# A change to a kernel

A Trainium2 kernel in raw Bass. Each change is traced through the code before it is run; then its result is given, and at the end why.

## The inputs

From the reference program:

~~~python
kernel_name = 'mk_perceiver_d1_seqx_r8_231b06'
~~~

The reference program's inputs, by name, type and shape:

~~~text
x: float32 [64, 64, 128]
ctx_1024: float32 [64, 128, 128]
mask_SxS2_bk1: bool [64, 128]
L0_xattn_Wq: float32 [128, 128]
L0_xattn_Wk: float32 [128, 128]
L0_xattn_Wv: float32 [128, 128]
L0_xattn_wq_h: float32 [128, 8]
L0_xattn_bq_h: float32 [8]
L0_xattn_wk_h: float32 [128, 8]
L0_xattn_bk_h: float32 [8]
L0_xattn_wv_h: float32 [128, 8]
L0_xattn_bv_h: float32 [8]
L0_xattn_Wo: float32 [128, 128]
L0_attn_Wq: float32 [128, 128]
L0_attn_bq: float32 [128]
L0_attn_Wk: float32 [2, 128, 128]
L0_attn_bk: float32 [2, 128]
L0_attn_Wv: float32 [2, 128, 128]
L0_attn_bv: float32 [2, 128]
L0_attn_Wo: float32 [128, 128]
L0_attn_bo: float32 [128]
L0_attn_ln_g: float32 [128]
L0_attn_ln_b: float32 [128]
L0_ffn_ln1_g: float32 [128]
L0_ffn_ln1_b: float32 [128]
L0_ffn_Wqkv: float32 [128, 384]
L0_ffn_Wproj: float32 [128, 128]
L0_ffn_ln2_g: float32 [128]
L0_ffn_ln2_b: float32 [128]
L0_ffn_Wgate: float32 [128, 8]
L0_ffn_W1: float32 [8, 128, 512]
L0_ffn_b1: float32 [8, 512]
L0_ffn_W2: float32 [8, 512, 128]
L0_ffn_b2: float32 [8, 128]
~~~

## The kernel

This version passes the check below. Parts that the changes do not touch are left out, as marked.

~~~python
from contextlib import ExitStack
import concourse.bass as bass
from concourse import mybir
ALU = mybir.AluOpType
ACT = mybir.ActivationFunctionType
F32 = mybir.dt.float32
BF16 = mybir.dt.bfloat16
U32 = mybir.dt.uint32
U8 = mybir.dt.uint8
X = mybir.AxisListType.X
P = 128
D = 128
B, S = 64, 64
KEYS = 128
H, HD = 16, 8
HH = H // 2
HH_DVE = 5
E, CAP = 8, 1024
FF = 512
FC = FF // P
U = 4
GROUPS = B * S // (U * P)
TB = 2
GB = U * TB
EPS = 1e-5
LN_STEPS = 2 * U + 1
SCALE = float(HD) ** -0.5
SLOTS = E * CAP
ZERO_STORES = 4
KV_BANK = (0, 1, 2, 0)
STATE_BANK = ((2, 0), (1, 0))
VW = HD + 1
C_IDENT = 0
C_COS = C_IDENT + P
C_SIN = C_COS + HD // 2
C_NSIN = C_SIN + HD // 2
C_BLOCK = C_NSIN + HD // 2
C_HEAD = C_BLOCK + D
C_RANK = C_HEAD + HH
C_EOFF = C_RANK + E
C_WIDTH = C_EOFF + E
L_IDENT = 0
L_TRI = L_IDENT + P
L_ONES = L_TRI + P
L_CAUSAL = L_ONES + P
L_WIDTH = L_CAUSAL + HH * S
def build_program(nc, t, out):
    xs = nc.dram_tensor("expert_in", [SLOTS, D], F32, kind="Internal").ap()
    ys = nc.dram_tensor("expert_out", [SLOTS, D], F32, kind="Internal").ap()
    x_groups = t["x"].rearrange("(g u w) s d -> g (w s) u d", u=U, w=TB)
    out_groups = out.rearrange("(g u w) s d -> g (w s) u d", u=U, w=TB)
    ctx_groups = t["ctx_1024"].rearrange("(g b) k d -> g k b d", b=GB)
    xs_rows = xs.rearrange("(e p r) d -> e p r d", e=E, p=P)
    ys_rows = ys.rearrange("(e p r) d -> e p r d", e=E, p=P)
    w1_rows = t["w1"]
    w2_rows = t["w2"].rearrange("e (c p) d -> e p c d", p=P)
    with ExitStack() as ctx:
        def sb(name, shape, dt=F32):
            return ctx.enter_context(nc.sbuf_tensor(name, shape, dt))
        names = """const_in weights_in zero_done prep prep_mm prep_cast presets prepared x_in ctx_in
            ln0 z0 z0T_mm ctxT_mm z0T ctxT q0_mm k0_mm v0_mm q0 k0 v0 s0_mm s0_step nmax0 p0 p0T_mm p0T o0_mm o0 y0_mm
            rsum0 x1 ln1 z1 z1T_mm z1T q1_mm q1 kv_mm kv state_mm state_half state o1_mm ln2 n1 n1T_mm n1T y1_mm x1c x2
            ln3 h h_T_mm hT qk_mm qk v_mm vx rope_a rope_b qkr qkT_mm qT kT kx kx_act
            s_mm smax ssub probs pT_mm pT pv_mm rsum attn attnT_mm attnT proj_mm z2 xp ln4 h2n h2g h2 h2T_mm h2T
            logit_mm route shift expd selected pos_mm slots scattered resid saved d_done
            w_in0 w_in1 rows_in0 rows_in1 tok_mm tok hid_mm hid exp_mm expert_out expert_stored
            root0 root1 root2 root3 root4 idx gathered0 gathered1 gather_free partial result result_stored""".split()
        s = {n: ctx.enter_context(nc.semaphore(n)) for n in names}
        cf = sb("const_f32", [P, C_WIDTH])
        cl = sb("const_bf16", [P, L_WIDTH], BF16)
        cl_f32 = sb("const_low_f32", [P, L_WIDTH])
        ident = cf[:, C_IDENT:C_IDENT + P]
# ... lines 73 to 76 left out
        head_mask = cf[:, C_HEAD:C_HEAD + HH]
        rank = cf[:, C_RANK:C_RANK + E]
        eoff = cf[:, C_EOFF:C_EOFF + E]
        ident_l = cl[:, L_IDENT:L_IDENT + P]
        tri_l = cl[:, L_TRI:L_TRI + P]
        ones_l = cl[:, L_ONES:L_ONES + P]
        causal_l = cl[:, L_CAUSAL:L_CAUSAL + HH * S]
# ... lines 84 to 108 left out
        g2 = sb("g2", [P, D])
        b2ln = sb("b2ln", [P, D])
        wgate = sb("wgate", [P, E])
        b1c = sb("b1c", [P, E * FC])
        b2 = sb("b2", [P, E, D])
        zeros = sb("zeros", [P, 2048])
        x_sb = sb("x_sb", [P, U, D])
        ctx_sb = sb("ctx_sb", [P, GB, D])
        ln_parts = sb("ln_parts", [P, 5, U, 6])
# ... lines 118 to 123 left out
        ctxT = sb("ctxT", [P, GB * KEYS])
# ... lines 125 to 128 left out
        smax0 = sb("smax0", [P, U])
        nmax0 = sb("nmax0", [P, U])
# ... lines 131 to 139 left out
        half_state = sb("half_state", [P, 2, TB, 2, D])
        state = sb("state", [P, 2, TB, 2, D])
        z2 = sb("z2", [P, U, D])
        h = sb("h", [P, U, D])
        hT = sb("hT", [P, U * P])
        qk = sb("qk", [P, U, 2 * D])
        rope_a = sb("rope_a", [P, U, 2 * D])
        rope_b = sb("rope_b", [P, U, 2 * D])
        qkr = sb("qkr", [P, U, 2 * D])
        vx = sb("vx", [P, GB, H // 2, 2, VW])
        qblk = sb("qblk", [P, U, 2, P])
# ... lines 151 to 153 left out
        probs = sb("probs", [P, 2, H * S])
        pT = sb("pT", [P, 2, H // 2, P])
        rsum = sb("rsum", [P, U, H])
        attn = sb("attn", [P, U, D])
        attnT = sb("attnT", [P, U * P])
        xp = sb("xp", [P, U, D])
        h2 = sb("h2", [P, U, D])
        h2T = sb("h2T", [P, U * P])
        lg = sb("lg", [P, 2, U, E])
        first = sb("first", [P, 2, U])
# ... lines 164 to 175 left out
        slot = sb("slot", [P, 6, 2, U])
        scatter_idx = sb("scatter_idx", [P, 2, U], U32)
        resid = sb("resid", [P, GROUPS, U, D])
        slots_all = sb("slots_all", [P, GROUPS, 2, U], U32)
        moments_all = sb("moments_all", [P, GROUPS, 2, U])
        gates_all = sb("gates_all", [P, GROUPS, 2, U])
        w1_sb = [sb(f"w1_sb{n}", [P, FF]) for n in range(2)]
        w2_sb = [sb(f"w2_sb{n}", [P, FC, D]) for n in range(2)]
        rows = [b[:, :, :].rearrange("p u (r d) -> p (u r) d", r=2) for b in (rope_a, rope_b)]
        tokT = sb("tokT", [P, 2, 512])
        hid = kx[:, :, :, :, :].rearrange("p (c v) h j k -> p c (v h) (j k)", c=2)
        y_sb = [kv[:, 2 * n:2 * n + 2, :].rearrange("p u (r d) -> p (u r) d", r=4) for n in range(2)]
        gather_idx = [sb(f"gather_idx{n}", [P, 2, U], U32) for n in range(2)]
        gathered = [b[:, :, :].rearrange("p (k v) (r d) -> p k (v r) d", k=2, r=2) for b in (qk, qkr)]
        bank = [ctx.enter_context(nc.psum_tensor(f"bank{n}", [P, 512], F32)) for n in range(8)]
        block = ctx.enter_context(nc.Block())
        def wait_apart(eng, sem, count):
            count = eng.compute_val(count)
            eng.wait_ge(s["weights_in"], 16 * len(LOADS))
            eng.wait_ge(sem, count)
        def wait_past(eng, sem, count):
            if not (isinstance(count, int) and count <= 0):
                eng.wait_ge(sem, count)
        def of_group(kept, g):
            return kept[:, bass.ds(g, 1), :, :].rearrange("p g a b -> p (g a) b")
        def pipeline(eng, iteration):
            iteration(0, None, None)
            iteration(1, 0, None)
            with eng.Fori(0, GROUPS - 2) as g:
                iteration(g + 2, g + 1, g)
            iteration(None, GROUPS - 1, GROUPS - 2)
            iteration(None, None, GROUPS - 1)
        def run(step, g, *more):
            if g is not None:
                step(g, *more)
        def over_tiles(ap, width):
            return ap.unsqueeze(1).broadcast_to([P, U, width])
        def per_tile(b):
            return b[:, :].rearrange("p (u n) -> p u n", u=U)
        LOADS = [(cf[:, :], t["const_f32"]), (cl_f32[:, :], t["const_low"]),
# ... lines 216 to 225 left out
        def _(sp):
            for dst, src in LOADS:
                sp.dma_start(dst, src).then_inc(s["weights_in"], 16)
            sp.dma_start(ctx_sb[:, :, :], ctx_groups[0]).then_inc(s["ctx_in"], 16)
            sp.dma_start(x_sb[:, :, :], x_groups[0]).then_inc(s["x_in"], 16)
            with sp.Fori(0, GROUPS - 1) as g:
                sp.wait_ge(s["ctxT_mm"], (g + 1) * 2)
                sp.dma_start(ctx_sb[:, :, :], ctx_groups[bass.ds(g + 1, 1)].rearrange("a k b d -> (a k) b d"))\
                    .then_inc(s["ctx_in"], 16)
                sp.wait_ge(s["x1"], (g + 1) * U)
                sp.dma_start(x_sb[:, :, :], x_groups[bass.ds(g + 1, 1)].rearrange("a k b d -> (a k) b d"))\
                    .then_inc(s["x_in"], 16)
            def load_expert(e, n, wait_rows=False):
                w_in, rows_in = (s["w_in0"], s["w_in1"])[n], (s["rows_in0"], s["rows_in1"])[n]
                sp.dma_start(w1_sb[n][:, :], w1_rows[bass.ds(e, 1)].rearrange("a p f -> (a p) f"))\
                    .then_inc(w_in, 16)
                sp.dma_start(w2_sb[n][:, :, :], w2_rows[bass.ds(e, 1)].rearrange("a p c d -> (a p) c d"))\
                    .then_inc(w_in, 16)
                sp.dma_start(rows[n], xs_rows[bass.ds(e, 1)].rearrange("a p r d -> (a p) r d"))\
                    .then_inc(rows_in, 16)
            def store_expert(e, n):
                sp.wait_ge(s["expert_out"], (e + 1) * 2)
                sp.dma_start(ys_rows[bass.ds(e, 1)].rearrange("a p r d -> (a p) r d"), y_sb[n])\
                    .then_inc(s["expert_stored"], 16)
                sp.wait_ge(s["expert_stored"], (e + 1) * 16)
            sp.wait_ge(s["scattered"], (GROUPS * U * 2 + ZERO_STORES) * 16)
            for n in range(2):
                load_expert(n, n)
            with sp.Fori(0, E // 2 - 1) as i:
                for n in range(2):
                    store_expert(i * 2 + n, n)
                    load_expert(i * 2 + (n + 2), n)
            for n in range(2):
                store_expert(E - 2 + n, n)
            with sp.Fori(0, GROUPS) as g:
                sp.wait_ge(s["result"], (g + 1) * U)
                sp.dma_start(out_groups[bass.ds(g, 1)].rearrange("a p u d -> (a p) u d"),
                             resid[:, bass.ds(g, 1), :, :].rearrange("p a u d -> p (a u) d"))\
                    .then_inc(s["result_stored"], 16)
            sp.wait_ge(s["result_stored"], GROUPS * 16)
        @block.gpsimd
        def _(pool):
            pool.memset(zeros[:, :], 0.0).then_inc(s["zero_done"], 1)
            pool.wait_ge(s["zero_done"], 1)
            for n in range(ZERO_STORES):
                pool.dma_start(xs.rearrange("(n p r) d -> n p (r d)", n=ZERO_STORES, p=P)[n], zeros[:, :])\
                    .then_inc(s["scattered"], 16)
            pool.memset(qblk[:, :, :, :], 0.0).then_inc(s["presets"], 1)
            pool.memset(vx[:, :, :, :, :], 0.0).then_inc(s["presets"], 1)
            pool.memset(count[:, :, :], 0.0).then_inc(s["presets"], 1)
            pool.memset(xp[:, :, :], 0.0).then_inc(s["resid"], 1)
            pool.memset(minus_half[:, :, :], -0.5).then_inc(s["presets"], 1)
            pool.wait_ge(s["presets"], 4)
            pool.memset(vx[0:S, :, :, 0, HD:VW], 1.0).then_inc(s["presets"], 1)
            pool.memset(vx[S:P, :, :, 1, HD:VW], 1.0).then_inc(s["presets"], 1)
            pool.wait_ge(s["weights_in"], 16 * len(LOADS))
            pool.wait_ge(s["prepared"], 1)
            pool.wait_ge(s["scattered"], ZERO_STORES * 16)
            def root(g, ln, steps, first, many, done):
                pool.wait_ge(ln, (g + 1) * steps)
                pool.tensor_tensor(rstd[:, first:first + many, :], var_eps[:, first:first + many, :],
                                   minus_half[:, 0:many, :], ALU.pow).then_inc(done, 1)
# ... lines 288 to 291 left out
            def b_rope(g):
                pool.wait_ge(s["qk"], (g + 1) * 2)
                halves = qk[:, :, :].rearrange("p u (c k f) -> p (u c) k f", k=2, f=4)
                crossed = rope_b[:, :, :].rearrange("p u (c k f) -> p (u c) k f", k=2, f=4)
                for k, table in ((0, nsin), (1, sin)):
                    pool.tensor_tensor(crossed[:, :, k, :], halves[:, :, 1 - k, :],
                                       table.unsqueeze(1).broadcast_to([P, U * 2 * H, 4]), ALU.mult)\
                        .then_inc(s["rope_b"], 1)
            def c_norm(g):
                pool.wait_ge(s["h2n"], (g + 1) * U)
                pool.tensor_tensor(h2[:, :, :], h2[:, :, :], over_tiles(g2[:, :], D), ALU.mult)\
                    .then_inc(s["h2g"], 1)
                pool.wait_ge(s["h2g"], g + 1)
                pool.tensor_tensor(h2[:, :, :], h2[:, :, :], over_tiles(b2ln[:, :], D), ALU.add)\
                    .then_inc(s["h2"], 1)
            def c_residual(g):
                pool.wait_ge(s["xp"], g + 1)
                pool.tensor_tensor(of_group(resid, g), of_group(resid, g), xp[:, :, :], ALU.add)\
                    .then_inc(s["resid"], 1)
            def c_scatter(g, k):
                if k == 0:
                    wait_apart(pool, s["slots"], g + 1)
                    pool.wait_ge(s["h2"], g + 1)
                for u in range(U):
                    pool.indirect_dma_start(
                        xs, bass.IndirectOffsetOnAxis(scatter_idx[:, k, u:u + 1], 0), h2[:, u, :], None,
                        bounds_check=SLOTS - 1, oob_is_err=False).then_inc(s["scattered"], 16)
            def iteration(a, b, c):
                run(root, a, s["ln0"], LN_STEPS, 0, 1, s["root0"])
                run(root, b, s["ln3"], LN_STEPS + 1, 3, 2, s["root3"])
                run(root, c, s["ln4"], LN_STEPS, 5, 1, s["root4"])
                run(b_rope, b)
                run(c_norm, c)
                run(c_residual, c)
                run(c_scatter, c, 0)
                run(root, a, s["ln1"], LN_STEPS, 1, 1, s["root1"])
                run(a_offset, a)
                run(c_scatter, c, 1)
                run(root, a, s["ln2"], LN_STEPS, 2, 1, s["root2"])
            pipeline(pool, iteration)
            pool.wait_ge(s["expert_stored"], E * 16)
            with pool.Fori(0, GROUPS // 2) as i:
                for n in range(2):
                    pool.wait_ge(s["gather_free"], i * 2 + (n + 1))
                    pool.tensor_copy(gather_idx[n][:, :, :],
                                     slots_all[:, bass.ds(i * 2 + n, 1), :, :].rearrange("p a k u -> p (a k) u"))\
                        .then_inc(s["idx"], 1)
                    wait_apart(pool, s["idx"], i * 2 + (n + 1))
                    for k in range(2):
                        for u in range(U):
                            pool.indirect_dma_start(
                                gathered[n][:, k, u, :], None, ys,
                                bass.IndirectOffsetOnAxis(gather_idx[n][:, k, u:u + 1], 0))\
                                .then_inc((s["gathered0"], s["gathered1"])[n], 16)
        @block.scalar
        def _(act):
            act.wait_ge(s["weights_in"], 16 * len(LOADS))
            act.wait_ge(s["prepared"], 1)
            act.wait_ge(s["presets"], 6)
            def a_context(g, n):
                act.wait_ge(s["ctxT_mm"], g * 2 + n + 1)
                act.activation(ctxT[:, n * 512:(n + 1) * 512], bank[n][:, :], ACT.Copy).then_inc(s["ctxT"], 1)
            def a_z0T(g):
                act.wait_ge(s["z0T_mm"], g + 1)
                act.activation(zT[:, :], bank[2][:, :], ACT.Copy).then_inc(s["z0T"], 1)
            def a_keys(g, n):
                act.wait_ge(s["k0_mm"], g * 2 + n + 1)
# ... lines 359 to 403 left out
            def b_exp(g, u):
                act.wait_ge(s["ssub"], g * U + u + 1)
                act.activation(probs[:, u % 2, :], probs[:, u % 2, :], ACT.Exp, scale=SCALE)\
                    .then_inc(s["probs"], 1)
            def b_probs_T(g, u, n):
                act.wait_ge(s["pT_mm"], (g * U + u) * 2 + n + 1)
                act.activation(pT[:, u % 2, 4 * n:4 * n + 4, :],
                               bank[5][:, :].rearrange("p (j t) -> p j t", j=4), ACT.Copy).then_inc(s["pT"], 1)
            def c_attnT(g):
                act.wait_ge(s["attnT_mm"], g + 1)
                act.activation(attnT[:, :], bank[7][:, :], ACT.Copy).then_inc(s["attnT"], 1)
            def c_h2T(g):
                act.wait_ge(s["h2T_mm"], g + 1)
                act.activation(h2T[:, :], bank[7][:, :], ACT.Copy).then_inc(s["h2T"], 1)
            def c_gates(g):
                act.wait_ge(s["expd"], g * 2 + 1)
                act.activation(expd[:, :, :], shifted[:, :, :], ACT.Exp).then_inc(s["expd"], 1)
            def iteration(a, b, c):
                run(a_context, a, 0)
                run(a_context, a, 1)
                run(c_attnT, c)
                run(a_z0T, a)
                run(b_hT, b)
                run(a_keys, a, 0)
                run(a_keys, a, 1)
                run(a_queries, a)
                run(c_h2T, c)
                run(b_qkT, b)
                run(b_keys, b, 0)
                run(b_keys, b, 1)
                run(a_softmax, a)
                run(a_p0T, a)
                run(c_gates, c)
                run(a_values, a)
                run(b_exp, b, 0)
                run(a_z1T, a)
                run(b_exp, b, 1)
                run(b_probs_T, b, 0, 0)
                run(b_probs_T, b, 0, 1)
                run(b_exp, b, 2)
                run(b_probs_T, b, 1, 0)
                run(a_q1, a)
                run(b_probs_T, b, 1, 1)
                run(b_exp, b, 3)
                run(b_probs_T, b, 2, 0)
                run(b_probs_T, b, 2, 1)
                run(b_probs_T, b, 3, 0)
                run(b_probs_T, b, 3, 1)
                run(a_n1T, a)
            pipeline(act, iteration)
            with act.Fori(0, E) as e:
                for c in range(2):
                    for f in range(FC):
                        wait_apart(act, s["hid_mm"], e * (2 * FC) + c * FC + f + 1)
                        act.activation(hid[:, c, f, :], bank[2 + f][:, :], ACT.Gelu,
                                       bias=b1c[:, bass.ds(e * FC + f, 1)]).then_inc(s["hid"], 1)
        @block.vector
        def _(dve):
            dve.wait_ge(s["weights_in"], 16 * len(LOADS))
            dve.tensor_reduce(wo_sum[:, :], wo_heads[:, :, :].rearrange("p h d -> p d h"), X, ALU.add)\
                .then_inc(s["prep"], 1)
            dve.tensor_copy(cl[:, :], cl_f32[:, :]).then_inc(s["prep_cast"], 1)
            dve.tensor_copy(fill[:, :], mask_u8[:, :]).then_inc(s["prep_cast"], 1)
            dve.wait_ge(s["prep_cast"], 2)
            dve.tensor_scalar(keep[:, :], fill[:, :], -1.0, 1.0, ALU.mult, ALU.add).then_inc(s["prep_cast"], 1)
            dve.wait_ge(s["prep_cast"], 3)
            dve.tensor_scalar(fill[:, :], fill[:, :], -1e9 / SCALE, None, ALU.mult).then_inc(s["prep"], 1)
            dve.tensor_tensor(wq1[:, :], wq1[:, :], ident, ALU.add).then_inc(s["prep"], 1)
            for k in range(4):
                dve.tensor_tensor(wkv[:, k * D:(k + 1) * D], wkv[:, k * D:(k + 1) * D], ident, ALU.add)\
                    .then_inc(s["prep_cast"], 1)
            dve.tensor_scalar(wo1_g[:, :], wo1[:, :], cols[:, 0:1], None, ALU.mult).then_inc(s["prep"], 1)
            dve.tensor_scalar(wqkv_g[:, :], wqkv[:, :], cols[:, 2:3], None, ALU.mult).then_inc(s["prep"], 1)
            for n in range(2):
                dve.tensor_scalar(bcols[:, n, :], ident, 0.0, cols[:, 2 * n + 1:2 * n + 2], ALU.mult, ALU.add)\
                    .then_inc(s["prep_cast"], 1)
            dve.wait_ge(s["prep_mm"], 1)
            dve.tensor_copy(xw[:, :, :], bank[0][:, 0:3 * HD].rearrange("p (c d) -> p c d", c=3))\
                .then_inc(s["prep"], 1)
            dve.tensor_copy(bqk[:, :], bank[1][:, 0:2 * D]).then_inc(s["prep"], 1)
            dve.tensor_copy(bv[0:S, :], bank[1][0:S, 2 * D:2 * D + D // 2]).then_inc(s["prep_cast"], 1)
            dve.tensor_copy(bv[S:P, :], bank[1][S:P, 2 * D + D // 2:3 * D]).then_inc(s["prep"], 1)
            dve.wait_ge(s["prep_cast"], 10)
            dve.tensor_tensor(c1[:, :], bank[2][:, 0:D], bo1[:, :], ALU.add).then_inc(s["prep"], 1)
            dve.wait_ge(s["prep"], 9)
            dve.memset(smax0[:, :], 0.0).then_inc(s["d_done"], 1)
            dve.memset(rsum0[:, :], 0.0).then_inc(s["prepared"], 1)
            dve.memset(nmax0[:, :], 0.0).then_inc(s["gather_free"], 2)
            dve.wait_ge(s["presets"], 6)
            def stats(g, n, sem, src, steps=LN_STEPS):
                at = 5 if n == 4 else n
                for u in range(U):
                    dve.bn_stats(ln_parts[:, n, u, :], src(u)).then_inc(sem, 1)
                wait_apart(dve, sem, g * steps + U)
                for u in range(U):
                    dve.bn_aggr(mv[:, n, u, :], ln_parts[:, n, u, :]).then_inc(sem, 1)
                dve.wait_ge(sem, g * steps + 2 * U)
                dve.tensor_scalar(var_eps[:, at, :], mv[:, n, :, 1], EPS, None, ALU.add).then_inc(sem, 1)
            def normalise(dst, n, k, src, sem):
                for u in range(U):
                    dve.tensor_scalar(dst[:, u, :], src(u), mv[:, n, u, 0:1], rstd[:, k, u:u + 1],
                                      ALU.subtract, ALU.mult).then_inc(sem, 1)
            def x2_tile(g, u):
                return resid[:, bass.ds(g, 1), u, :].rearrange("p a d -> p (a d)")
# ... lines 508 to 527 left out
                dve.tensor_scalar(nmax0[:, :], smax0[:, :], -SCALE, None, ALU.mult).then_inc(s["nmax0"], 1)
# ... lines 529 to 601 left out
                dve.tensor_tensor(qkr[:, :, :], rope_a[:, :, :], rope_b[:, :, :], ALU.add).then_inc(s["qkr"], 1)
# ... lines 603 to 644 left out
            def c_xp(g):
                dve.wait_ge(s["proj_mm"], g + 1)
                dve.wait_ge(s["resid"], g + 1)
                dve.wait_ge(s["z2"], (g + 1) * U)
                dve.tensor_tensor(xp[:, :, :], per_tile(bank[7]), z2[:, :, :], ALU.add).then_inc(s["xp"], 1)
                dve.wait_ge(s["xp"], g + 1)
                stats(g, 4, s["ln4"], lambda u: xp[:, u, :])
            def c_norm(g):
                dve.wait_ge(s["root4"], g + 1)
                dve.wait_ge(s["scattered"], g * (U * 2 * 16) + ZERO_STORES * 16)
                normalise(h2, 4, 5, lambda u: xp[:, u, :], s["h2n"])
            route_steps = 25
            step = [0]
            def link(g, ins):
                step[0] += 1
                ins.then_inc(s["route"], 1)
                dve.wait_ge(s["route"], g * route_steps + step[0])
            def over_experts(ap):
                return ap.unsqueeze(2).broadcast_to([P, U, E])
            def c_select(g):
# ... lines 665 to 682 left out
            def c_slots(g):
# ... lines 684 to 697 left out
                                          ALU.mult, ALU.add))
                link(g, dve.tensor_tensor(slot[:, 4, :, :], slot[:, 2, :, :], slot[:, 3, :, :], ALU.add))
                dve.tensor_copy(scatter_idx[:, :, :], slot[:, 4, :, :]).then_inc(s["slots"], 1)
                dve.tensor_copy(of_group(slots_all, g), slot[:, 2, :, :])
                dve.wait_ge(s["expd"], (g + 1) * 2)
                link(g, dve.tensor_reduce(esum[:, :], expd[:, :, 0:E], X, ALU.add))
                link(g, dve.reciprocal(gate[:, 0, :], esum[:, :]))
# ... lines 705 to 708 left out
            def iteration(a, b, c):
                run(b_stats, b)
                run(a_stats0, a)
                run(c_z2, c)
                run(b_norm, b)
                run(a_norm0, a)
                run(c_xp, c)
                run(b_qk, b, 0)
                run(b_qk, b, 1)
                run(b_rope, b)
                run(c_norm, c)
                run(b_values, b)
                run(b_rope_sum, b)
                run(a_v0, a)
                run(a_softmax, a)
                run(b_keys, b, 0)
                run(b_keys, b, 1)
                run(c_select, c)
                run(a_rsum0, a)
                run(c_slots, c)
                run(b_shift, b, 0)
                run(a_x1, a)
                run(a_norm1, a)
                run(b_shift, b, 1)
                run(a_kv, a, 0)
                run(b_shift, b, 2)
                run(a_kv, a, 1)
                run(b_attention, b, 0)
                run(a_kv, a, 2)
                run(a_kv, a, 3)
                run(b_attention, b, 1)
                run(b_shift, b, 3)
                run(a_state, a, 0)
                run(a_state, a, 1)
                run(b_attention, b, 2)
                run(a_stats2, a)
                run(b_attention, b, 3)
                run(a_norm2, a)
                run(a_x2, a)
            pipeline(dve, iteration)
            with dve.Fori(0, E // 2) as i:
                for n in range(2):
                    for c in range(2):
                        dve.wait_ge(s["tok_mm"], i * 4 + (2 * n + c + 1))
                        dve.tensor_copy(tokT[:, c, :], bank[c][:, :]).then_inc(s["tok"], 1)
                    for c in range(2):
                        dve.wait_ge(s["exp_mm"], i * 4 + (2 * n + c + 1))
                        dve.tensor_tensor(y_sb[n][:, 4 * c:4 * c + 4, :], per_tile(bank[6 + c]),
                                          b2[:, bass.ds(i * 2 + n, 1), :].broadcast_to([P, 4, D]), ALU.add)\
                            .then_inc(s["expert_out"], 1)
            with dve.Fori(0, GROUPS // 2) as i:
                for n in range(2):
                    dve.wait_ge((s["gathered0"], s["gathered1"])[n], (i + 1) * (U * 2 * 16))
                    for k in range(2):
                        for u in range(U):
                            acc = resid[:, bass.ds(i * 2 + n, 1), u, :].rearrange("p a d -> p (a d)")
                            if k == 1:
                                dve.wait_ge(s["partial"], i * (2 * U) + (n * U + u + 1))
                            ins = dve.scalar_tensor_tensor(
                                out=acc, in0=gathered[n][:, k, u, :],
                                scalar=gates_all[:, bass.ds(i * 2 + n, 1), k, u:u + 1].rearrange("p a u -> p (a u)"),
                                in1=acc, op0=ALU.mult, op1=ALU.add)
                            ins.then_inc(s["partial"] if k == 0 else s["result"], 1)
                    dve.wait_ge(s["result"], i * (2 * U) + (n + 1) * U)
                    dve.memset(smax0[:, :], 0.0).then_inc(s["gather_free"], 1)
        @block.tensor
        def _(pe):
            pe.wait_ge(s["weights_in"], 16 * len(LOADS))
            for k in range(3):
                pe.matmul(bank[0][:, k * HD:(k + 1) * HD], xw_T[:, k, :], xw_h[:, k, :], start=True, stop=True)
            pe.wait_ge(s["prep_cast"], 9)
            pe.matmul(bank[1][:, 0:3 * D], bcols[:, 1, :], wqkv[:, :], start=True, stop=True)
            pe.matmul(bank[2][:, 0:D], bcols[:, 0, :], wo1[:, :], start=True, stop=True).then_inc(s["prep_mm"], 1)
            pe.wait_ge(s["prepared"], 1)
            pe.wait_ge(s["presets"], 6)
            def transposes(dst, src, sem, ready, counts):
                for u in range(U):
# ... lines 786 to 794 left out
            def a_z0T(g):
                transposes(bank[2], z, s["z0T_mm"], s["z0"], g * U)
# ... lines 797 to 817 left out
            def a_p0T(g):
                transposes(bank[2], p0, s["p0T_mm"], s["p0"], g * U)
# ... lines 820 to 832 left out
            def a_z1T(g):
                transposes(bank[2], z, s["z1T_mm"], s["z1"], g * U)
# ... lines 835 to 868 left out
            def a_n1T(g):
                transposes(bank[1], z, s["n1T_mm"], s["n1"], g * U)
# ... lines 871 to 942 left out
            def c_h2T(g):
                pe.wait_ge(s["h2"], g + 1)
                for u in range(U):
                    mm = pe.transpose(bank[7][:, u * P:(u + 1) * P], h2[:, u, :], ident)
                mm.then_inc(s["h2T_mm"], 1)
# ... lines 948 to 964 left out
            def iteration(a, b, c):
                run(a_context, a, 0)
                run(a_context, a, 1)
                run(c_attnT, c)
                run(c_project, c)
                run(a_z0T, a)
                run(a_keys, a, 0)
                run(a_keys, a, 1)
                run(b_hT, b)
                run(b_qk, b, 0)
                run(b_qk, b, 1)
                run(b_values, b)
                run(a_queries, a)
                run(a_v0, a)
                run(c_h2T, c)
                run(c_logits, c)
                run(a_scores, a)
                run(b_qkT, b)
                run(a_p0T, a)
                run(a_values, a)
                run(c_count, c)
                run(b_scores, b, 0)
                run(a_y0, a)
                run(a_z1T, a)
                run(b_scores, b, 1)
                run(b_probs_T, b, 0, 0)
                run(a_kv, a, 0)
                run(b_probs_T, b, 0, 1)
                run(a_kv, a, 1)
                run(b_scores, b, 2)
                run(b_attend, b, 0)
                run(a_kv, a, 2)
                run(b_probs_T, b, 1, 0)
                run(a_kv, a, 3)
                run(b_probs_T, b, 1, 1)
                run(a_q1, a)
                run(b_scores, b, 3)
                run(b_attend, b, 1)
                run(a_states, a, 0)
                run(b_probs_T, b, 2, 0)
                run(b_probs_T, b, 2, 1)
                run(a_states, a, 1)
                run(b_attend, b, 2)
                run(b_probs_T, b, 3, 0)
                run(a_read_states, a)
                run(b_probs_T, b, 3, 1)
                run(b_attend, b, 3)
                run(a_n1T, a)
                run(a_y1, a)
            pipeline(pe, iteration)
            with pe.Fori(0, E // 2) as i:
                for n in range(2):
                    pe.wait_ge((s["w_in0"], s["w_in1"])[n], (i + 1) * 32)
                    pe.wait_ge((s["rows_in0"], s["rows_in1"])[n], (i + 1) * 16)
                    for c in range(2):
                        for r in range(4):
                            mm = pe.transpose(bank[c][:, r * P:(r + 1) * P], rows[n][:, 4 * c + r, :], ident)
                        mm.then_inc(s["tok_mm"], 1)
                    for c in range(2):
                        pe.wait_ge(s["tok"], i * 4 + (2 * n + c + 1))
# ... lines 1025 to 1036 left out
def constants():
# ... lines 1038 to 1047 left out
    f[:, C_HEAD:C_HEAD + HH] = (p[:, None] // HD) % HH == np.arange(HH)[None, :]
    f[:, C_RANK:C_RANK + E] = E - np.arange(E)
    f[:, C_EOFF:C_EOFF + E] = np.arange(E) * CAP - 1
    b = np.zeros((P, L_WIDTH), np.float32)
    b[:, L_IDENT:L_IDENT + P] = np.eye(P)
    b[:, L_TRI:L_TRI + P] = p[:, None] <= p[None, :]
    b[:, L_ONES:L_ONES + P] = 1.0
# ... lines 1055 to 1057 left out
def kernel(**inputs):
# ... lines 1059 to 1097 left out
    t = {
        n: nc.dram_tensor("in_" + n, list(v.shape), mybir.dt.from_np(v.dtype), kind="ExternalInput").ap()
        for n, v in arrays.items()}
    out = nc.dram_tensor("out", [B, S, D], F32, kind="ExternalOutput").ap()
# ... lines 1102 to 1105 left out
~~~

## The check

Each version is built for the chip and then run in the instruction-level simulator with its race detector on. The run must end, and the outputs must be finite and agree with the reference within bounds. A version can fail by a data race, a semaphore race, a deadlock, NaN or inf, wrong values, a read of memory that it has not written, or a refusal by the build. The simulator fills memory that was never written with NaN and refuses most reads of bytes that still belong to an earlier tile. The race detector takes semaphore waits and drains, with what follows from them, as order. Queue order serves between TensorE's matmuls and transposes, except in the row-tile case below; on another engine it does not order a compute instruction's write after an earlier compute instruction's read, whatever the distance. It also counts as data races, when nothing orders them, two engines on one PSUM bank and 32-partition quadrant, reads included; two matmuls from different row tiles of one tiling mode into one bank and quadrant; and two Pool instructions in which different Q7 cores both read or both write the same 16 partitions, the cores being counted from each operand's start partition. A wait on an engine's compute instruction covers its earlier compute instructions. Most reads of SBUF or PSUM bytes last written under another tensor's name are refused, padding included.

## Change 1, to the kernel above

~~~diff
--- before.py
+++ after.py
@@ -26,7 +26,10 @@
 LN_STEPS = 2 * U + 1
 SCALE = float(HD) ** -0.5
 SLOTS = E * CAP
+TOKENS = B * S
 ZERO_STORES = 4
+ROW = D + 1
+EMPTY = 65536.0
 KV_BANK = (0, 1, 2, 0)
 STATE_BANK = ((2, 0), (1, 0))
 VW = HD + 1
@@ -38,33 +41,36 @@
 C_HEAD = C_BLOCK + D
 C_RANK = C_HEAD + HH
 C_EOFF = C_RANK + E
-C_WIDTH = C_EOFF + E
+C_ROWID = C_EOFF + E
+C_WIDTH = C_ROWID + 2 * U
 L_IDENT = 0
 L_TRI = L_IDENT + P
 L_ONES = L_TRI + P
 L_CAUSAL = L_ONES + P
 L_WIDTH = L_CAUSAL + HH * S
 def build_program(nc, t, out):
-    xs = nc.dram_tensor("expert_in", [SLOTS, D], F32, kind="Internal").ap()
-    ys = nc.dram_tensor("expert_out", [SLOTS, D], F32, kind="Internal").ap()
+    xs = nc.dram_tensor("expert_in", [SLOTS, ROW], F32, kind="Internal").ap()
+    contributions = nc.dram_tensor("contributions", [2 * TOKENS, D], F32, kind="Internal").ap()
+    contributions_of = contributions.rearrange("(k g p u) d -> g p k u d", k=2, g=GROUPS, p=P)
     x_groups = t["x"].rearrange("(g u w) s d -> g (w s) u d", u=U, w=TB)
     out_groups = out.rearrange("(g u w) s d -> g (w s) u d", u=U, w=TB)
     ctx_groups = t["ctx_1024"].rearrange("(g b) k d -> g k b d", b=GB)
     xs_rows = xs.rearrange("(e p r) d -> e p r d", e=E, p=P)
-    ys_rows = ys.rearrange("(e p r) d -> e p r d", e=E, p=P)
     w1_rows = t["w1"]
     w2_rows = t["w2"].rearrange("e (c p) d -> e p c d", p=P)
     with ExitStack() as ctx:
         def sb(name, shape, dt=F32):
             return ctx.enter_context(nc.sbuf_tensor(name, shape, dt))
-        names = """const_in weights_in zero_done prep prep_mm prep_cast presets prepared x_in ctx_in
+        names = """const_in weights_in prep prep_mm prep_cast presets prepared x_in ctx_in
             ln0 z0 z0T_mm ctxT_mm z0T ctxT q0_mm k0_mm v0_mm q0 k0 v0 s0_mm s0_step nmax0 p0 p0T_mm p0T o0_mm o0 y0_mm
             rsum0 x1 ln1 z1 z1T_mm z1T q1_mm q1 kv_mm kv state_mm state_half state o1_mm ln2 n1 n1T_mm n1T y1_mm x1c x2
             ln3 h h_T_mm hT qk_mm qk v_mm vx rope_a rope_b qkr qkT_mm qT kT kx kx_act
             s_mm smax ssub probs pT_mm pT pv_mm rsum attn attnT_mm attnT proj_mm z2 xp ln4 h2n h2g h2 h2T_mm h2T
             logit_mm route shift expd selected pos_mm slots scattered resid saved d_done
             w_in0 w_in1 rows_in0 rows_in1 tok_mm tok hid_mm hid exp_mm expert_out expert_stored
-            root0 root1 root2 root3 root4 idx gathered0 gathered1 gather_free partial result result_stored""".split()
+            root0 root1 root2 root3 root4 blank_done row_id h2_twin y_idx
+            contributed partial result result_stored""".split()
+        names += [f"joined{g}" for g in range(GROUPS)]
         s = {n: ctx.enter_context(nc.semaphore(n)) for n in names}
         cf = sb("const_f32", [P, C_WIDTH])
         cl = sb("const_bf16", [P, L_WIDTH], BF16)
@@ -77,6 +83,7 @@
         head_mask = cf[:, C_HEAD:C_HEAD + HH]
         rank = cf[:, C_RANK:C_RANK + E]
         eoff = cf[:, C_EOFF:C_EOFF + E]
+        row_id0 = cf[:, C_ROWID:C_ROWID + 2 * U].rearrange("p (k u) -> p k u", k=2)
         ident_l = cl[:, L_IDENT:L_IDENT + P]
         tri_l = cl[:, L_TRI:L_TRI + P]
         ones_l = cl[:, L_ONES:L_ONES + P]
@@ -111,7 +118,7 @@
         wgate = sb("wgate", [P, E])
         b1c = sb("b1c", [P, E * FC])
         b2 = sb("b2", [P, E, D])
-        zeros = sb("zeros", [P, 2048])
+        blank = sb("blank", [P, 8, ROW])
         x_sb = sb("x_sb", [P, U, D])
         ctx_sb = sb("ctx_sb", [P, GB, D])
         ln_parts = sb("ln_parts", [P, 5, U, 6])
@@ -143,8 +150,9 @@
         h = sb("h", [P, U, D])
         hT = sb("hT", [P, U * P])
         qk = sb("qk", [P, U, 2 * D])
-        rope_a = sb("rope_a", [P, U, 2 * D])
-        rope_b = sb("rope_b", [P, U, 2 * D])
+        rope_space = [sb(f"rope_space{n}", [P, 8, ROW]) for n in range(2)]
+        rope_a, rope_b = [b[:, :, :].rearrange("p r d -> p (r d)")[:, 0:U * 2 * D]
+                          .rearrange("p (u c) -> p u c", u=U) for b in rope_space]
         qkr = sb("qkr", [P, U, 2 * D])
         vx = sb("vx", [P, GB, H // 2, 2, VW])
         qblk = sb("qblk", [P, U, 2, P])
@@ -157,7 +165,9 @@
         attn = sb("attn", [P, U, D])
         attnT = sb("attnT", [P, U * P])
         xp = sb("xp", [P, U, D])
-        h2 = sb("h2", [P, U, D])
+        h2_rows = sb("h2_rows", [P, 2, U, ROW])
+        h2 = h2_rows[:, 0, :, 0:D]
+        row_id = h2_rows[:, :, :, D]
         h2T = sb("h2T", [P, U * P])
         lg = sb("lg", [P, 2, U, E])
         first = sb("first", [P, 2, U])
@@ -176,17 +186,20 @@
         slot = sb("slot", [P, 6, 2, U])
         scatter_idx = sb("scatter_idx", [P, 2, U], U32)
         resid = sb("resid", [P, GROUPS, U, D])
-        slots_all = sb("slots_all", [P, GROUPS, 2, U], U32)
         moments_all = sb("moments_all", [P, GROUPS, 2, U])
         gates_all = sb("gates_all", [P, GROUPS, 2, U])
         w1_sb = [sb(f"w1_sb{n}", [P, FF]) for n in range(2)]
         w2_sb = [sb(f"w2_sb{n}", [P, FC, D]) for n in range(2)]
-        rows = [b[:, :, :].rearrange("p u (r d) -> p (u r) d", r=2) for b in (rope_a, rope_b)]
+        rows = rope_space
         tokT = sb("tokT", [P, 2, 512])
         hid = kx[:, :, :, :, :].rearrange("p (c v) h j k -> p c (v h) (j k)", c=2)
         y_sb = [kv[:, 2 * n:2 * n + 2, :].rearrange("p u (r d) -> p (u r) d", r=4) for n in range(2)]
-        gather_idx = [sb(f"gather_idx{n}", [P, 2, U], U32) for n in range(2)]
-        gathered = [b[:, :, :].rearrange("p (k v) (r d) -> p k (v r) d", k=2, r=2) for b in (qk, qkr)]
+        y_idx = [sb(f"y_idx{n}", [P, 8], U32) for n in range(2)]
+        joined = [b[:, :, :].rearrange("p (k v) (r d) -> p k (v r) d", k=2, r=2) for b in (qk, qkr)]
+        joined += [b[:, :, :].rearrange("p (k u) d -> p k u d", k=2) for b in (ctx_sb,)]
+        joined += [ctxT[:, :].rearrange("p (k u d) -> p k u d", k=2, u=U)]
+        joined += [b[:, :, :, :, :].rearrange("p k b u d -> p k (b u) d") for b in (half_state, state)]
+        joined += [probs[:, n, :].rearrange("p (k u d) -> p k u d", k=2, u=U) for n in range(2)]
         bank = [ctx.enter_context(nc.psum_tensor(f"bank{n}", [P, 512], F32)) for n in range(8)]
         block = ctx.enter_context(nc.Block())
         def wait_apart(eng, sem, count):
@@ -235,41 +248,35 @@
                 sp.wait_ge(s["x1"], (g + 1) * U)
                 sp.dma_start(x_sb[:, :, :], x_groups[bass.ds(g + 1, 1)].rearrange("a k b d -> (a k) b d"))\
                     .then_inc(s["x_in"], 16)
-            def load_expert(e, n, wait_rows=False):
-                w_in, rows_in = (s["w_in0"], s["w_in1"])[n], (s["rows_in0"], s["rows_in1"])[n]
+            def load_rows(e, n):
+                sp.dma_start(rows[n][:, :, :], xs_rows[bass.ds(e, 1)].rearrange("a p r d -> (a p) r d"))\
+                    .then_inc((s["rows_in0"], s["rows_in1"])[n], 16)
+            def load_weights(e, n):
+                w_in = (s["w_in0"], s["w_in1"])[n]
                 sp.dma_start(w1_sb[n][:, :], w1_rows[bass.ds(e, 1)].rearrange("a p f -> (a p) f"))\
                     .then_inc(w_in, 16)
                 sp.dma_start(w2_sb[n][:, :, :], w2_rows[bass.ds(e, 1)].rearrange("a p c d -> (a p) c d"))\
                     .then_inc(w_in, 16)
-                sp.dma_start(rows[n], xs_rows[bass.ds(e, 1)].rearrange("a p r d -> (a p) r d"))\
-                    .then_inc(rows_in, 16)
-            def store_expert(e, n):
-                sp.wait_ge(s["expert_out"], (e + 1) * 2)
-                sp.dma_start(ys_rows[bass.ds(e, 1)].rearrange("a p r d -> (a p) r d"), y_sb[n])\
-                    .then_inc(s["expert_stored"], 16)
-                sp.wait_ge(s["expert_stored"], (e + 1) * 16)
+            for n in range(2):
+                load_weights(n, n)
             sp.wait_ge(s["scattered"], (GROUPS * U * 2 + ZERO_STORES) * 16)
             for n in range(2):
-                load_expert(n, n)
+                load_rows(n, n)
             with sp.Fori(0, E // 2 - 1) as i:
                 for n in range(2):
-                    store_expert(i * 2 + n, n)
-                    load_expert(i * 2 + (n + 2), n)
-            for n in range(2):
-                store_expert(E - 2 + n, n)
-            with sp.Fori(0, GROUPS) as g:
-                sp.wait_ge(s["result"], (g + 1) * U)
-                sp.dma_start(out_groups[bass.ds(g, 1)].rearrange("a p u d -> (a p) u d"),
-                             resid[:, bass.ds(g, 1), :, :].rearrange("p a u d -> p (a u) d"))\
-                    .then_inc(s["result_stored"], 16)
-            sp.wait_ge(s["result_stored"], GROUPS * 16)
+                    sp.wait_ge(s["tok_mm"], i * 4 + (2 * n + 2))
+                    sp.wait_ge(s["y_idx"], i * 2 + (n + 1))
+                    load_rows(i * 2 + (n + 2), n)
+                    sp.wait_ge(s["exp_mm"], i * 4 + (2 * n + 2))
+                    load_weights(i * 2 + (n + 2), n)
+            sp.wait_ge(s["contributed"], (GROUPS * 2 + SLOTS // P) * 16)
+            for g in range(GROUPS):
+                sp.dma_start(joined[g], contributions_of[g]).then_inc(s[f"joined{g}"], 16)
         @block.gpsimd
         def _(pool):
-            pool.memset(zeros[:, :], 0.0).then_inc(s["zero_done"], 1)
-            pool.wait_ge(s["zero_done"], 1)
-            for n in range(ZERO_STORES):
-                pool.dma_start(xs.rearrange("(n p r) d -> n p (r d)", n=ZERO_STORES, p=P)[n], zeros[:, :])\
-                    .then_inc(s["scattered"], 16)
+            pool.memset(blank[:, :, :], 0.0).then_inc(s["blank_done"], 1)
+            pool.wait_ge(s["blank_done"], 1)
+            pool.memset(blank[:, :, D:ROW], EMPTY).then_inc(s["blank_done"], 1)
             pool.memset(qblk[:, :, :, :], 0.0).then_inc(s["presets"], 1)
             pool.memset(vx[:, :, :, :, :], 0.0).then_inc(s["presets"], 1)
             pool.memset(count[:, :, :], 0.0).then_inc(s["presets"], 1)
@@ -279,6 +286,11 @@
             pool.memset(vx[0:S, :, :, 0, HD:VW], 1.0).then_inc(s["presets"], 1)
             pool.memset(vx[S:P, :, :, 1, HD:VW], 1.0).then_inc(s["presets"], 1)
             pool.wait_ge(s["weights_in"], 16 * len(LOADS))
+            pool.wait_ge(s["blank_done"], 2)
+            for n in range(ZERO_STORES):
+                pool.dma_start(xs.rearrange("(n p a r) d -> n p a r d", n=ZERO_STORES, p=P, r=8)[n],
+                               blank[:, :, :].unsqueeze(1).broadcast_to([P, SLOTS // (ZERO_STORES * P * 8), 8, ROW]))\
+                    .then_inc(s["scattered"], 16)
             pool.wait_ge(s["prepared"], 1)
             pool.wait_ge(s["scattered"], ZERO_STORES * 16)
             def root(g, ln, steps, first, many, done):
@@ -299,11 +311,13 @@
                         .then_inc(s["rope_b"], 1)
             def c_norm(g):
                 pool.wait_ge(s["h2n"], (g + 1) * U)
-                pool.tensor_tensor(h2[:, :, :], h2[:, :, :], over_tiles(g2[:, :], D), ALU.mult)\
-                    .then_inc(s["h2g"], 1)
+                pool.tensor_tensor(h2, h2, over_tiles(g2[:, :], D), ALU.mult).then_inc(s["h2g"], 1)
                 pool.wait_ge(s["h2g"], g + 1)
-                pool.tensor_tensor(h2[:, :, :], h2[:, :, :], over_tiles(b2ln[:, :], D), ALU.add)\
-                    .then_inc(s["h2"], 1)
+                pool.tensor_tensor(h2, h2, over_tiles(b2ln[:, :], D), ALU.add).then_inc(s["h2"], 1)
+            def c_blank(g):
+                for k in range(2):
+                    pool.dma_start(contributions_of[bass.ds(g, 1)].rearrange("a p k u d -> (a p) k u d")[:, k],
+                                   blank[:, 0:U, 0:D]).then_inc(s["contributed"], 16)
             def c_residual(g):
                 pool.wait_ge(s["xp"], g + 1)
                 pool.tensor_tensor(of_group(resid, g), of_group(resid, g), xp[:, :, :], ALU.add)\
@@ -312,9 +326,12 @@
                 if k == 0:
                     wait_apart(pool, s["slots"], g + 1)
                     pool.wait_ge(s["h2"], g + 1)
+                    pool.wait_ge(s["row_id"], g + 2)
+                else:
+                    wait_apart(pool, s["h2_twin"], g + 1)
                 for u in range(U):
                     pool.indirect_dma_start(
-                        xs, bass.IndirectOffsetOnAxis(scatter_idx[:, k, u:u + 1], 0), h2[:, u, :], None,
+                        xs, bass.IndirectOffsetOnAxis(scatter_idx[:, k, u:u + 1], 0), h2_rows[:, k, u, :], None,
                         bounds_check=SLOTS - 1, oob_is_err=False).then_inc(s["scattered"], 16)
             def iteration(a, b, c):
                 run(root, a, s["ln0"], LN_STEPS, 0, 1, s["root0"])
@@ -322,6 +339,7 @@
                 run(root, c, s["ln4"], LN_STEPS, 5, 1, s["root4"])
                 run(b_rope, b)
                 run(c_norm, c)
+                run(c_blank, c)
                 run(c_residual, c)
                 run(c_scatter, c, 0)
                 run(root, a, s["ln1"], LN_STEPS, 1, 1, s["root1"])
@@ -329,20 +347,16 @@
                 run(c_scatter, c, 1)
                 run(root, a, s["ln2"], LN_STEPS, 2, 1, s["root2"])
             pipeline(pool, iteration)
-            pool.wait_ge(s["expert_stored"], E * 16)
-            with pool.Fori(0, GROUPS // 2) as i:
+            with pool.Fori(0, E // 2) as i:
                 for n in range(2):
-                    pool.wait_ge(s["gather_free"], i * 2 + (n + 1))
-                    pool.tensor_copy(gather_idx[n][:, :, :],
-                                     slots_all[:, bass.ds(i * 2 + n, 1), :, :].rearrange("p a k u -> p (a k) u"))\
-                        .then_inc(s["idx"], 1)
-                    wait_apart(pool, s["idx"], i * 2 + (n + 1))
-                    for k in range(2):
-                        for u in range(U):
+                    wait_apart(pool, s["y_idx"], i * 2 + (n + 1))
+                    for c in range(2):
+                        wait_apart(pool, s["expert_out"], i * 4 + (2 * n + c + 1))
+                        for r in range(4 * c, 4 * c + 4):
                             pool.indirect_dma_start(
-                                gathered[n][:, k, u, :], None, ys,
-                                bass.IndirectOffsetOnAxis(gather_idx[n][:, k, u:u + 1], 0))\
-                                .then_inc((s["gathered0"], s["gathered1"])[n], 16)
+                                contributions, bass.IndirectOffsetOnAxis(y_idx[n][:, r:r + 1], 0), y_sb[n][:, r, :],
+                                None, bounds_check=2 * TOKENS - 1, oob_is_err=False)\
+                                .then_inc(s["contributed"], 16)
         @block.scalar
         def _(act):
             act.wait_ge(s["weights_in"], 16 * len(LOADS))
@@ -415,6 +429,9 @@
             def c_h2T(g):
                 act.wait_ge(s["h2T_mm"], g + 1)
                 act.activation(h2T[:, :], bank[7][:, :], ACT.Copy).then_inc(s["h2T"], 1)
+            def c_twin(g):
+                act.wait_ge(s["h2"], g + 1)
+                act.activation(h2_rows[:, 1, :, 0:D], h2, ACT.Copy).then_inc(s["h2_twin"], 1)
             def c_gates(g):
                 act.wait_ge(s["expd"], g * 2 + 1)
                 act.activation(expd[:, :, :], shifted[:, :, :], ACT.Exp).then_inc(s["expd"], 1)
@@ -428,6 +445,7 @@
                 run(a_keys, a, 1)
                 run(a_queries, a)
                 run(c_h2T, c)
+                run(c_twin, c)
                 run(b_qkT, b)
                 run(b_keys, b, 0)
                 run(b_keys, b, 1)
@@ -457,6 +475,12 @@
                         wait_apart(act, s["hid_mm"], e * (2 * FC) + c * FC + f + 1)
                         act.activation(hid[:, c, f, :], bank[2 + f][:, :], ACT.Gelu,
                                        bias=b1c[:, bass.ds(e * FC + f, 1)]).then_inc(s["hid"], 1)
+            with act.Fori(0, GROUPS) as g:
+                act.wait_ge(s["result"], (g + 1) * U)
+                act.dma_start(out_groups[bass.ds(g, 1)].rearrange("a p u d -> (a p) u d"),
+                              resid[:, bass.ds(g, 1), :, :].rearrange("p a u d -> p (a u) d"))\
+                    .then_inc(s["result_stored"], 16)
+            act.wait_ge(s["result_stored"], GROUPS * 16)
         @block.vector
         def _(dve):
             dve.wait_ge(s["weights_in"], 16 * len(LOADS))
@@ -488,7 +512,7 @@
             dve.wait_ge(s["prep"], 9)
             dve.memset(smax0[:, :], 0.0).then_inc(s["d_done"], 1)
             dve.memset(rsum0[:, :], 0.0).then_inc(s["prepared"], 1)
-            dve.memset(nmax0[:, :], 0.0).then_inc(s["gather_free"], 2)
+            dve.tensor_copy(row_id, row_id0).then_inc(s["row_id"], 1)
             dve.wait_ge(s["presets"], 6)
             def stats(g, n, sem, src, steps=LN_STEPS):
                 at = 5 if n == 4 else n
@@ -653,6 +677,8 @@
                 dve.wait_ge(s["root4"], g + 1)
                 dve.wait_ge(s["scattered"], g * (U * 2 * 16) + ZERO_STORES * 16)
                 normalise(h2, 4, 5, lambda u: xp[:, u, :], s["h2n"])
+                dve.wait_ge(s["row_id"], g + 1)
+                dve.tensor_scalar(row_id, row_id, float(P * U), None, ALU.add).then_inc(s["row_id"], 1)
             route_steps = 25
             step = [0]
             def link(g, ins):
@@ -698,7 +724,6 @@
                                           ALU.mult, ALU.add))
                 link(g, dve.tensor_tensor(slot[:, 4, :, :], slot[:, 2, :, :], slot[:, 3, :, :], ALU.add))
                 dve.tensor_copy(scatter_idx[:, :, :], slot[:, 4, :, :]).then_inc(s["slots"], 1)
-                dve.tensor_copy(of_group(slots_all, g), slot[:, 2, :, :])
                 dve.wait_ge(s["expd"], (g + 1) * 2)
                 link(g, dve.tensor_reduce(esum[:, :], expd[:, :, 0:E], X, ALU.add))
                 link(g, dve.reciprocal(gate[:, 0, :], esum[:, :]))
@@ -748,6 +773,9 @@
             pipeline(dve, iteration)
             with dve.Fori(0, E // 2) as i:
                 for n in range(2):
+                    wait_apart(dve, s["contributed"], i * (2 * 8 * 16) + (n + 1) * (8 * 16))
+                    dve.wait_ge((s["rows_in0"], s["rows_in1"])[n], (i + 1) * 16)
+                    dve.tensor_copy(y_idx[n][:, :], rows[n][:, :, D]).then_inc(s["y_idx"], 1)
                     for c in range(2):
                         dve.wait_ge(s["tok_mm"], i * 4 + (2 * n + c + 1))
                         dve.tensor_copy(tokT[:, c, :], bank[c][:, :]).then_inc(s["tok"], 1)
@@ -756,21 +784,16 @@
                         dve.tensor_tensor(y_sb[n][:, 4 * c:4 * c + 4, :], per_tile(bank[6 + c]),
                                           b2[:, bass.ds(i * 2 + n, 1), :].broadcast_to([P, 4, D]), ALU.add)\
                             .then_inc(s["expert_out"], 1)
-            with dve.Fori(0, GROUPS // 2) as i:
-                for n in range(2):
-                    dve.wait_ge((s["gathered0"], s["gathered1"])[n], (i + 1) * (U * 2 * 16))
-                    for k in range(2):
-                        for u in range(U):
-                            acc = resid[:, bass.ds(i * 2 + n, 1), u, :].rearrange("p a d -> p (a d)")
-                            if k == 1:
-                                dve.wait_ge(s["partial"], i * (2 * U) + (n * U + u + 1))
-                            ins = dve.scalar_tensor_tensor(
-                                out=acc, in0=gathered[n][:, k, u, :],
-                                scalar=gates_all[:, bass.ds(i * 2 + n, 1), k, u:u + 1].rearrange("p a u -> p (a u)"),
-                                in1=acc, op0=ALU.mult, op1=ALU.add)
-                            ins.then_inc(s["partial"] if k == 0 else s["result"], 1)
-                    dve.wait_ge(s["result"], i * (2 * U) + (n + 1) * U)
-                    dve.memset(smax0[:, :], 0.0).then_inc(s["gather_free"], 1)
+            for g in range(GROUPS):
+                dve.wait_ge(s[f"joined{g}"], 16)
+                for k in range(2):
+                    for u in range(U):
+                        if k == 1:
+                            dve.wait_ge(s["partial"], g * U + u + 1)
+                        dve.scalar_tensor_tensor(
+                            out=resid[:, g, u, :], in0=joined[g][:, k, u, :], scalar=gates_all[:, g, k, u:u + 1],
+                            in1=resid[:, g, u, :], op0=ALU.mult, op1=ALU.add)\
+                            .then_inc(s["partial"] if k == 0 else s["result"], 1)
         @block.tensor
         def _(pe):
             pe.wait_ge(s["weights_in"], 16 * len(LOADS))
@@ -1018,7 +1041,7 @@
                     pe.wait_ge((s["rows_in0"], s["rows_in1"])[n], (i + 1) * 16)
                     for c in range(2):
                         for r in range(4):
-                            mm = pe.transpose(bank[c][:, r * P:(r + 1) * P], rows[n][:, 4 * c + r, :], ident)
+                            mm = pe.transpose(bank[c][:, r * P:(r + 1) * P], rows[n][:, 4 * c + r, 0:D], ident)
                         mm.then_inc(s["tok_mm"], 1)
                     for c in range(2):
                         pe.wait_ge(s["tok"], i * 4 + (2 * n + c + 1))
@@ -1048,6 +1071,8 @@
     f[:, C_HEAD:C_HEAD + HH] = (p[:, None] // HD) % HH == np.arange(HH)[None, :]
     f[:, C_RANK:C_RANK + E] = E - np.arange(E)
     f[:, C_EOFF:C_EOFF + E] = np.arange(E) * CAP - 1
+    place = np.arange(2)[None, :, None] * TOKENS + p[:, None, None] * U + np.arange(U)[None, None, :] - P * U
+    f[:, C_ROWID:C_ROWID + 2 * U] = place.reshape(P, 2 * U)
     b = np.zeros((P, L_WIDTH), np.float32)
     b[:, L_IDENT:L_IDENT + P] = np.eye(P)
     b[:, L_TRI:L_TRI + P] = p[:, None] <= p[None, :]
~~~

### Trace

1. The diff in order:
 - Constants: ROW=129, EMPTY=65536, TOKENS=4096, and eight more constant columns for `C_ROWID`.
 - DRAM: `xs` rows become 129 wide. `ys` goes and `contributions` [8192,128] comes.
 - Semaphores: `blank_done`, `row_id`, `h2_twin`, `y_idx`, `contributed` and `joined0..7` are new. `zero_done`, `idx`, `gathered0/1` and `gather_free` go.
 - SBUF: `blank`, `rope_space0/1`, `h2_rows`, `y_idx0/1`, and eight `joined` views over old buffers.
 - SP: `load_rows` and `load_weights` are split, the expert stores are gone, and the `joined` loads come last.
 - Pool: blank presets, `c_blank`, two-row scatters and expert scatters to `contributions`.
 - Act: `c_twin` and the output stores. DVE: `row_id` update, `y_idx` copy, final sum. PE: `rows[n][:, 4*c+r, 0:D]`. Host: `place`.

2. Shapes. GROUPS = 4096/512 = 8, and `joined` has 2+1+1+2+2 = 8 views. `ctxT` is 8*128 = 1024 wide = 2*4*128. `state` gives k=2, (b u)=4, d=128. Each half of `probs` has 1024. The blank store has SLOTS/(4*128*8) = 2 for `a`, so both sides are [128,2,8,129]. These agree.

3. Row ids. `place` is k*4096 + p*4 + u - 512, and `c_norm(g)` adds 512, giving k*4096 + g*512 + p*4 + u. This is the flat row of "(k g p u) d". Group 0 starts at row 0, and the last row is 8191, equal to the bounds limit. Empty rows carry 65536, beyond 8191, so they are dropped. All values are below 2^24 and exact in fp32. The values close.

4. Is `row_id` written before use? `dve.tensor_copy(row_id, row_id0)` brings the semaphore to 1. `c_norm(0)` waits for 1 and adds, making 2. Pool waits `g + 2` = 2. For g=7 it waits for 9 and gets 9. The scatters of group g-1 read these bytes, and DVE waits `scattered >= g*128+64` before it writes. No scatter of group g has been issued then, because it needs `h2` of g. That wait is exact.

5. The twin half. Act writes `h2_rows[:, 1, :, 0:D]` after `h2 >= g+1`, which follows the `scattered` wait in DVE's `c_norm(g)`, so the k=1 scatters of g-1 are finished. Pool's k=1 scatters wait `h2_twin >= g+1`. DVE's next write of `h2` waits for those scatters and so follows Act's read. Closed.

6. Pool presets. The `blank` memset to 0.0 and the column memset to 65536 are separated by `blank_done >= 1`, and the stores wait for 2. `c_blank` reads columns 0:D, which stay zero. The `scattered >= 64` wait precedes every row scatter, so `xs` is filled first.

7. SP expert loads. For i=0, n=0, `tok_mm >= 2` covers the transposes of `rows[0]` and `y_idx >= 1` covers DVE's read of column 128. `exp_mm >= 2` precedes the new weights. For i=2, n=1, the waits are 12, 6 and 12. Each `rows_in` semaphore has one load in flight. The `rope_space` padding is filled by the whole-row load before column D of its last row is read. Closed.

8. Final part. SP waits `(8*2 + 64)*16` = 1280, which is the total of all `contributed` increments: 16 blanks give 256 and 8 experts times 8 scatters give 1024. Everything has landed. The old users of the `joined` buffers precede the expert phase through Pool's `expert_out` waits. Each `joined{g}` has one DMA. `partial` runs to g*4+u+1, at most 32, and `result` to 32; Act's output waits use (g+1)*4. Closed.

9. Now DVE's partial wait on the shared semaphore: `wait_apart(dve, s["contributed"], i * (2 * 8 * 16) + (n + 1) * (8 * 16))`. For expert e it asks for (e+1)*128.
 - e=0 asks for 128, while 16 blank DMAs, 256 in all, were issued and no engine waited for any of them.
 - e=1 asks for 256. Expert 0's eight scatters may already be in flight, so up to 384 can arrive.
 - e=2 asks for 384 = 256 + 128, meant as blanks plus expert 0. DVE has already raised `expert_out` to 4, so Pool may have issued expert 1's scatters, and 512 can arrive.
 - e=7 asks for 1024, meant as through expert 5, with expert 6's scatters in flight and 1152 possible.

10. Can different increments meet the wait at e=2? Expert 1's scatters need `y_idx >= 2` and `expert_out >= 3`, both raised before DVE reaches the wait. Pool waits for no completion of expert 0's scatters. The Trainium skill's DMA page says two DMAs in flight that share a semaphore can fill each other's count, because up to 16 engines finish independently. So 384 can come from part of expert 0 and part of expert 1, and DVE then overwrites `y_idx[0]` and `y_sb[0]` while expert 0's scatters may still read them.

11. Does the same queue repair it? The page says each engine's +1 lands after that engine's earlier writes and that SWDGE posts from all 16. A later DMA's full 16 would thus imply the earlier ones, but this wait reads a sum over engines, and one engine may run ahead. The stated check takes waits and drains as order, and no wait separates these DMAs. Were the checker to complete Pool DMAs strictly in order, the thresholds would be exact; nothing printed supports that.

12. Blanks against expert scatters. Expert 0's scatters write `contributions` rows of any group. Pool orders them by `y_idx >= 1` and `expert_out >= 1`, behind DVE's 128 out of 256. The blanks of groups 4 to 7 may be unfinished. SP's full `scattered` wait concerns another semaphore; only the per-engine write order of the page would carry it over. As a DRAM ordering by waits, it is missing.

13. Most new accesses close by exact counts. The left-out bodies of the `a_` and `b_` steps are not judged. What stays open is `contributed`: its first partial wait, 128 of 256 outstanding, can already be met by any mix of blank DMAs, and from e=2 it should protect buffers but can be met by the other expert's increments. The unordered DRAM writes and the reuse of `y_sb` follow from it and come later. The forecast is a semaphore race, with a data race next, and a pass only if Pool's DMAs are taken to complete in order.

Verdict before the run: it fails with a semaphore race (chance of passing: 33 in 100).

### Result

The version failed with a semaphore race.

~~~text
SemaphoreRace: DVE (I-3595) waits for semaphore $218 contributed >= 384, which can be met by Pool (I-405) (incremented it to 272), Pool (I-408) (incremented it to 288), Pool (I-411) (incremented it to 304), Pool (I-414) (incremented it to 320), Pool (I-421) (incremented it to 336), Pool (I-424) (incremented it to 352), Pool (I-427) (incremented it to 368), Pool (I-430) (incremented it to 384) and also by Pool (I-441) (incremented it to 400), Pool (I-444) (incremented it to 416), Pool (I-447) (incremented it to 432), Pool (I-450) (incremented it to 448), Pool (I-457) (incremented it to 464), Pool (I-460) (incremented it to 480), Pool (I-463) (incremented it to 496), Pool (I-466) (incremented it to 512): on hardware the wait may pass after either.
~~~

## Trying a fix

Step 10 found it: DVE's wait for 384 counts expert 0's scatters (272 to 384), while expert 1's (400 to 512) can fill it. One semaphore per buffer parity orders each reuse; step 12's blanks get a full wait on Pool.

~~~diff
--- before.py
+++ after.py
@@ -70,5 +70,5 @@
             w_in0 w_in1 rows_in0 rows_in1 tok_mm tok hid_mm hid exp_mm expert_out expert_stored
             root0 root1 root2 root3 root4 blank_done row_id h2_twin y_idx
-            contributed partial result result_stored""".split()
+            contributed0 contributed1 partial result result_stored""".split()
         names += [f"joined{g}" for g in range(GROUPS)]
         s = {n: ctx.enter_context(nc.semaphore(n)) for n in names}
@@ -270,5 +270,6 @@
                     sp.wait_ge(s["exp_mm"], i * 4 + (2 * n + 2))
                     load_weights(i * 2 + (n + 2), n)
-            sp.wait_ge(s["contributed"], (GROUPS * 2 + SLOTS // P) * 16)
+            for n in range(2):
+                sp.wait_ge(s[f"contributed{n}"], (GROUPS + SLOTS // (2 * P)) * 16)
             for g in range(GROUPS):
                 sp.dma_start(joined[g], contributions_of[g]).then_inc(s[f"joined{g}"], 16)
@@ -318,5 +319,5 @@
                 for k in range(2):
                     pool.dma_start(contributions_of[bass.ds(g, 1)].rearrange("a p k u d -> (a p) k u d")[:, k],
-                                   blank[:, 0:U, 0:D]).then_inc(s["contributed"], 16)
+                                   blank[:, 0:U, 0:D]).then_inc(s[f"contributed{k}"], 16)
             def c_residual(g):
                 pool.wait_ge(s["xp"], g + 1)
@@ -348,4 +349,6 @@
                 run(root, a, s["ln2"], LN_STEPS, 2, 1, s["root2"])
             pipeline(pool, iteration)
+            for n in range(2):
+                pool.wait_ge(s[f"contributed{n}"], GROUPS * 16)
             with pool.Fori(0, E // 2) as i:
                 for n in range(2):
@@ -357,5 +360,5 @@
                                 contributions, bass.IndirectOffsetOnAxis(y_idx[n][:, r:r + 1], 0), y_sb[n][:, r, :],
                                 None, bounds_check=2 * TOKENS - 1, oob_is_err=False)\
-                                .then_inc(s["contributed"], 16)
+                                .then_inc(s[f"contributed{n}"], 16)
         @block.scalar
         def _(act):
@@ -774,5 +777,5 @@
             with dve.Fori(0, E // 2) as i:
                 for n in range(2):
-                    wait_apart(dve, s["contributed"], i * (2 * 8 * 16) + (n + 1) * (8 * 16))
+                    wait_apart(dve, s[f"contributed{n}"], i * (8 * 16) + GROUPS * 16)
                     dve.wait_ge((s["rows_in0"], s["rows_in1"])[n], (i + 1) * 16)
                     dve.tensor_copy(y_idx[n][:, :], rows[n][:, :, D]).then_inc(s["y_idx"], 1)
~~~

Each parity receives 128 from blanks and 128 per expert, so DVE asks for 128, 256, 384 and 512, and SP for 640. The next scatters of a parity need the `y_idx` raised after DVE's wait, so none can fill it early. Pool's two waits put every blank before every expert scatter. One semaphore is added. A data race or wrong values hidden behind the first error remain possible, but a pass is more likely. Chance of passing: 77 in 100.

The patched version failed with a data race.

~~~text
RaceCondition: Single-core race (core 0)
READ(resid) without proper synchronization with prior op WRITE(resid) which is Pool instruction #178, but this READ is only synchronized with Pool instructions through #175.
Prior Instruction I-356 :  PL TensorTensor wait:S[xp]>=8 out=[dt.float32@resid_set+3584:[[4096, 128], [1, 512]]] in=[dt.float32@resid_set+3584:[[4096, 128], [1, 512]], dt.float32@xp_set:[[512, 128], [1, 512]]] op=AluOpType.add  update:S[resid]++1
[cut]
~~~

### A second try, on top of the first

The first fault is gone, and one that it hid shows. Offset 3584 = 7 * 512 is group 7 of `resid`, which Pool #178, `c_residual(7)`, writes. The reading instruction is cut off; likely it is DVE's final `scalar_tensor_tensor`. The preset raises `resid` to 1 and group g's sum to g + 2, while `c_xp(g)` asks for g + 1, so DVE's last printed wait, 8, covers groups 0 to 6 only. The path through `contributed0`, `contributed1` and `joined{g}` carries completions of Pool's DMAs, which do not show an earlier Pool sum finished. The change removed Pool's `tensor_copy` and its `idx` wait, which covered that sum before the gathers. DVE has to wait for all 9 increments before the final loop, directly at the reader.

~~~diff
--- before.py
+++ after.py
@@ -788,4 +788,5 @@
                                           b2[:, bass.ds(i * 2 + n, 1), :].broadcast_to([P, 4, D]), ALU.add)\
                             .then_inc(s["expert_out"], 1)
+            dve.wait_ge(s["resid"], GROUPS + 1)
             for g in range(GROUPS):
                 dve.wait_ge(s[f"joined{g}"], 16)
~~~

The preset and eight group sums give exactly 9, the new threshold, so no further increment can meet the wait and it cannot deadlock: Pool finishes its pipeline before the expert loop that DVE has already passed. Act's stores follow through `result`. Other accesses of the final part are ordered through `joined{g}`, `partial` and `result`. What remains is a late race or wrong values in left-out lines, which looks less likely than a pass. Chance of passing: 85 in 100.

The patched version passed the check.

The last run confirms that the parity counts end the semaphore race and that the wait for 9 ends the data race on `resid`; the patched version was not run on a chip. It cures both faults and keeps the overlap of the two experts' scatters. Pool's waits for `GROUPS * 16` were tested only with the rest, and are likely more order than needed.

## Why change 1 failed

The deciding rule is the one that step 10 takes from the Trainium skill's DMA page: DMAs in flight together on one semaphore can fill each other's count. An increment that the wait leaves out and that can fill its count is safe only when it is ordered after the wait or after the increments that the wait counts; expert 1's are ordered after neither. In the original kernel SP waited for each store with `sp.wait_ge(s["expert_stored"], (e + 1) * 16)`.

The second fault has its own rule: completion of a DMA issued by Pool does not show that an earlier Pool compute instruction has finished, unless Pool had waited for it, or drained, before it issued the DMA. A wait on a later Pool compute instruction does show it, and `wait_apart(pool, s["idx"], i * 2 + (n + 1))` was such a wait.

A chip could be harmed by the first fault too: by that page, engines finish independently, so expert 0's source could be overwritten while still being read.

The trace in hindsight. The forecast was right about the semaphore race. Step 9's entry for e=2 and step 10 decided it, with the exact wait and both experts' scatters.

Step 13 is false in "128 of 256 outstanding". `c_norm(7)` waits `scattered` 960, exact at that point, and by the DMA page's strongly ordered increments the blanks of groups 0 to 6 have landed, so 224 is already reached. The blanks that this wait leaves out are ordered after those that it counts.

Step 12's "The blanks of groups 4 to 7 may be unfinished" falls likewise: `y_idx` follows `rows_in0`, which follows SP's full `scattered` wait of 1088. Step 13's "unordered DRAM writes" falls with it. The only run without the added Pool waits ended at the first fault.

Step 8 closed the final part without testing `resid`, and the second run shows a data race there. The patched version adds `dve.wait_ge(s["resid"], GROUPS + 1)`.

To carry over. When a change replaces a wait after each DMA by partial counts on a shared semaphore, list every DMA that may raise it before each wait passes and check that each one that the count leaves out is ordered after the wait or after the increments that it counts. When it removes a wait on an engine's instruction, check which earlier accesses of that engine the wait had covered.
